# A change to a kernel

A Trainium2 kernel in raw Bass. Each change is traced through the code before it is run; then its result is given, and at the end why.

## The inputs

From the reference program:

~~~python
kernel_name = 'mk_seq_postln_d4_jaxref_r8_ac17f0'
~~~

The reference program's inputs, by name, type and shape:

~~~text
L0_attn_x: float32 [8, 256, 128]
L0_attn_ig_w: float32 [8, 16, 16]
L0_attn_ig_b: float32 [8, 16]
L0_attn_ag_w: float32 [8, 16, 16]
L0_attn_ag_b: float32 [8, 16]
L0_attn_a_param: float32 [128]
L0_ffn_wqkv: float32 [2, 128, 1536]
L0_ffn_q_scale: float32 [2, 64]
L0_ffn_k_scale: float32 [2, 64]
L0_ffn_wo: float32 [2, 512, 128]
L0_ffn_ln_g: float32 [2, 128]
L0_ffn_ln_b: float32 [2, 128]
L0_ffn_w1: float32 [2, 128, 682]
L0_ffn_b1: float32 [2, 682]
L0_ffn_w2: float32 [2, 341, 128]
L0_ffn_b2: float32 [2, 128]
L1_attn_W_in: float32 [128, 512]
L1_attn_conv_w: float32 [256, 1, 4]
L1_attn_conv_b: float32 [256]
L1_attn_W_xproj: float32 [256, 33]
L1_attn_w_dt: float32 [256]
L1_attn_b_dt: float32 [256]
L1_attn_A_log: float32 [256, 16]
L1_attn_D_param: float32 [256]
L1_attn_W_out: float32 [256, 128]
L1_ffn_w_router: float32 [128, 32]
L1_ffn_w_gate: float32 [32, 128, 128]
L1_ffn_w_up: float32 [32, 128, 128]
L1_ffn_w_down: float32 [32, 128, 128]
L2_attn_la_wqs: float32 [16, 128, 64]
L2_attn_la_wks: float32 [16, 128, 64]
L2_attn_la_wvs: float32 [16, 128, 64]
L2_attn_la_pw: float32 [1024, 128]
L2_attn_la_pb: float32 [128]
L2_attn_la_g: float32 [128]
L2_attn_la_b: float32 [128]
L2_attn_lf_w1: float32 [128, 512]
L2_attn_lf_b1: float32 [512]
L2_attn_lf_w2: float32 [512, 128]
L2_attn_lf_b2: float32 [128]
L2_attn_lf_g: float32 [128]
L2_attn_lf_b: float32 [128]
L2_attn_sa_wqs: float32 [16, 128, 64]
L2_attn_sa_wks: float32 [16, 128, 64]
L2_attn_sa_wvs: float32 [16, 128, 64]
L2_attn_sa_pw: float32 [1024, 128]
L2_attn_sa_pb: float32 [128]
L2_attn_sa_g: float32 [128]
L2_attn_sa_b: float32 [128]
L2_attn_pf_w1: float32 [128, 512]
L2_attn_pf_b1: float32 [512]
L2_attn_pf_w2: float32 [512, 128]
L2_attn_pf_b2: float32 [128]
L2_attn_pf_g: float32 [128]
L2_attn_pf_b: float32 [128]
L2_ffn_router_w: float32 [8, 128]
L2_ffn_rg: float32 [8, 128, 512]
L2_ffn_ru: float32 [8, 128, 512]
L2_ffn_rd: float32 [8, 512, 128]
L2_ffn_sg: float32 [128, 1024]
L2_ffn_su: float32 [128, 1024]
L2_ffn_sd: float32 [1024, 128]
L3_attn_w_qkv: float32 [128, 384]
L3_attn_w_o: float32 [128, 128]
L3_attn_log_xi: float32 [16]
L3_ffn_weight: float32 [128, 128]
L3_ffn_alpha: float32 [1]
L3_ffn_bias: float32 [128]
~~~

## The kernel

This version passes the check below. Parts that the changes do not touch are left out, as marked.

~~~python
from collections import namedtuple
from contextlib import ExitStack
import numpy as np
import concourse.bass as bass
from concourse import mybir
F32 = mybir.dt.float32
I32 = mybir.dt.int32
U32 = mybir.dt.uint32
ALU = mybir.AluOpType
ACT = mybir.ActivationFunctionType
AX = mybir.AxisListType
P = 128
B, L, D = 8, 256, 128
T = B * L
NT = T // P
TPB = L // P
EPS = 1e-5
NEG = -1e30
WIN, LH, LDH = 64, 8, 64
INNER = LH * LDH
# ... lines 21 to 29 left out
AH, ADK, NL, DI = 16, 64, 32, 512
# ... lines 31 to 35 left out
        self.sem, self.per = sem, per
    def at(self, i, c):
        return i * self.per + c + 1
# ... lines 39 to 42 left out
def open_stage(nc, pool, spec):
    signals = {}
    for sem, word in zip(pool, spec.split(), strict=False):
        name, per = word.split(":")
        nc.sync.sem_inc(sem, 1)
        signals[name] = Signal(sem, int(per))
    assert len(signals) == len(spec.split())
    nc.all_engine_barrier()
    return group(**signals)
def close_stage(nc, pool):
    nc.all_engine_barrier(sems_to_clear=range(pool[0].num, pool[0].num + len(pool)))
def tables():
# ... lines 55 to 57 left out
    inv = (f(1.0) / f(10000.0) ** (half / f(LDH))).astype(f)
# ... lines 59 to 64 left out
    rope = np.stack([np.cos(fr) * sc, np.sin(fr) * sc * sign, np.cos(fr) / sc, np.sin(fr) / sc * sign], 1)
# ... lines 66 to 84 left out
    at, off = {}, 0
    for n, a in tables().items():
        at[n] = (off, a.shape[1])
# ... lines 88 to 90 left out
def norm_dve(dve, s, n, i, y, turned=True):
    if n.in_psum:
        dve.wait_ge(s.y_ready.sem, s.y_ready.at(i, 1))
    for t in range(TPB):
        last = dve.bn_stats(n.st[:, t, :], y[:, t, :])
    last.then_inc(s.stats.sem, 1)
    dve.wait_ge(s.stats.sem, s.stats.at(i, 1))
    dve.wait_ge(s.rstd.sem, s.rstd.at(i, 0))
    settle(dve, s)
    for t in range(TPB):
        last = dve.bn_aggr(n.mv[:, t, :], n.st[:, t, :])
    last.then_inc(s.agg.sem, 1)
    dve.wait_ge(s.rstd.sem, s.rstd.at(i, 1))
    if turned:
        dve.wait_ge(s.xnT_ready.sem, s.xnT_ready.at(i, 0))
    if n.keep:
        dve.wait_ge(s.kept.sem, s.kept.at(i, 0))
    for t in range(TPB):
        last = dve.tensor_scalar(n.xn[:, t, :], y[:, t, :], n.mv[:, t, 0:1], n.rstd[:, t:t + 1],
                                 ALU.subtract, ALU.mult)
    last.then_inc(s.xn_ready.sem, 1)
# ... lines 112 to 122 left out
def norm_pe(pe, s, n, i, psT):
    pe.wait_ge(s.xn_ready.sem, s.xn_ready.at(i, 1))
    for t in range(TPB):
        last = pe.transpose(psT[:, t * P:(t + 1) * P], n.xn[:, t, :], n.ident)
    last.then_inc(s.xnT_ready.sem, 1)
def norm_act(act, s, i, psT, dst, scale=1.0, bias=0.0):
    act.wait_ge(s.xnT_ready.sem, s.xnT_ready.at(i, 1))
    settle(act, s)
    act.activation(dst, psT, ACT.Identity, scale=scale, bias=bias).then_inc(s.x_updated.sem, 1)
def norm_buffers(ctx, nc, net, keep=False, in_psum=True):
# ... lines 133 to 136 left out
def stage_load(nc, net, io):
    s = open_stage(nc, net.pool, "xT_ps:4 xT_done:4 zero:1 in16:1 const:1")
    with nc.Block() as block:
# ... lines 140 to 164 left out
        def _(act):
            for dst, src in net.loads_act:
                act.dma_start(dst, src).then_inc(net.ld_moe, 16)
            for g in range(4):
                act.wait_ge(s.xT_ps.sem, s.xT_ps.at(0, g + 1))
                act.activation(net.xT[:, g * 512:(g + 1) * 512], net.bank[g][:, :], ACT.Copy).then_inc(s.xT_done.sem, 1)
# ... lines 171 to 179 left out
def stage_recurrence(nc, net, io):
    with ExitStack() as ctx:
# ... lines 182 to 193 left out
        with nc.Block() as block:
# ... lines 195 to 204 left out
            def _(pool):
# ... lines 206 to 214 left out
                with pool.Fori(0, B) as i:
                    pool.wait_ge(s.z_used.sem, s.z_used.at(i, 0))
                    pool.tensor_copy(z[:, :], gx[:, bass.ds(i * L, L)]).then_inc(s.z_ready.sem, 1)
                    norm_pool(pool, s, n, i)
            @block.tensor
            def _(pe):
# ... lines 221 to 226 left out
                with pe.Fori(0, B) as i:
# ... lines 228 to 231 left out
                    last.then_inc(s.y_ready.sem, 1)
# ... lines 233 to 257 left out
            def _(dve):
                v = s.v
                dve.wait_ge(s.soft.sem, s.soft.at(0, 3))
                dve.scalar_tensor_tensor(t2[:, :], ap_[:, :], 0.0, t1[:, :], ALU.max, ALU.add).then_inc(v.sem, 1)
# ... lines 262 to 265 left out
                dve.tensor_tensor(gx[:, :], gx[:, :], net.xT[:, :], ALU.mult).then_inc(v.sem, 1)
                dve.wait_ge(s.decay2.sem, s.decay2.at(0, 1))
                dve.tensor_scalar(m[:, :], m[:, :], -1.0, 1.0, ALU.mult, ALU.add).then_inc(v.sem, 1)
# ... lines 269 to 271 left out
                dve.tensor_tensor_scan(p[:, :], a[:, :], first[:, :], 0.0, ALU.mult, ALU.add).then_inc(v.sem, 1)
# ... lines 273 to 281 left out
                dve.tensor_tensor_scan(ga[:, :], later[:, :], gx[:, :], 0.0, ALU.mult, ALU.add).then_inc(v.sem, 1)
# ... lines 283 to 285 left out
                dve.tensor_tensor(gx[:, :], gx[:, :], net.xT[:, :], ALU.add).then_inc(s.h_ready.sem, 1)
# ... lines 287 to 290 left out
HPG = 4
# ... lines 292 to 295 left out
def attend_buffers(ctx, nc, net, H, dv, scale_by, mask_q, maskT, ring, out, tail):
    sb = lambda name, shape: ctx.enter_context(nc.sbuf_tensor(net.name(name), shape, F32))
    sb16 = lambda name, shape: ctx.enter_context(nc.sbuf_tensor(net.name(name), shape, mybir.dt.bfloat16))
    R = H // HPG
# ... lines 300 to 343 left out
def shifted_pe(pe, s, a, net, i, n, tail, q_at, k_at):
# ... lines 345 to 347 left out
    before = a.first["shifted"] + n - len(a.ring) - a.first["tail"]
# ... lines 349 to 353 left out
    heads = [r + a.R * m for m in range(HPG)]
# ... lines 355 to 382 left out
def normalise_dve(dve, s, a, i, o, o_read):
# ... lines 384 to 386 left out
    for (lo, hi), of in zip(units, out, strict=True):
        last = dve.reciprocal(a.inv[:, lo:hi], of[:, :, a.dv])
    last.then_inc(s.row_inv.sem, 1)
    dve.wait_ge(s.row_inv.sem, s.row_inv.at(i, 1))
    dve.wait_ge(o_read.sem, o_read.at(i, 0))
# ... lines 392 to 404 stand in the diff
        CH = INNER // P
        a = attend_buffers(ctx, nc, net, LH, LDH, QK_SCALE, net.tab("lmask").rearrange("p (t k) -> p t k", t=TPB), net.lmask16,
                           ring=(2, 3, 4), out=(5, 6, 7), tail=3)
        hT = sb("hT", [P, L])
        qsb = sb("scales", [P, 2, LDH])
        rope = sb("rope", [P, TPB, 4, LDH])
        NQ = 2 * TPB
        sq, rc, rs = (sb(n, [P, 2, INNER]) for n in ("squares", "rot_cos", "rot_sin"))
        rot = sb("rotated", [P, NQ, INNER])
        ss, rn = sb("sum_sq", [P, NQ, LH]), sb("inv_norm", [P, NQ, LH])
# ... lines 415 to 421 stand in the diff
        ident = net.tab("ident")
        tab4 = net.tab("rope").rearrange("p (t c d) -> p t c d", t=TPB, c=4)
        heads = lambda ap: ap.rearrange("p (h d) -> p h d", d=LDH)
        over_heads = lambda ap: ap.unsqueeze(1).to_broadcast([P, LH, ap.shape[1]])
        HF = LDH // 2
        ITEM = {("q", 0): 0, ("k", 0): 1, ("v", 0): 2, ("q", 1): 3, ("k", 1): 4, ("v", 1): 5, "turned": 6}
        qk_item = lambda m: ITEM["qk"[m % 2], m // 2]
        front_bank = lambda n: net.bank[n % 2]
        with nc.Block() as block:
# ... lines 431 to 436 left out
            def _(pool):
# ... lines 438 to 440 left out
                pool.memset(kT[:, :, :, :], 0.0).then_inc(s.clear.sem, 1)
                pool.wait_ge(net.ld_s, net.ld_s_count)
                for j in range(2):
                    qb = lambda x: x.unsqueeze(1).to_broadcast([P, TPB, x.shape[1]])
                    pool.tensor_tensor(rope[:, :, 2 * j, :], tab4[:, :, 2 * j, :], qb(qsb[:, j, :]), ALU.mult)
                    pool.tensor_tensor(rope[:, :, 2 * j + 1, 0:HF], tab4[:, :, 2 * j + 1, 0:HF], qb(qsb[:, j, HF:LDH]), ALU.mult)
                    last = pool.tensor_tensor(rope[:, :, 2 * j + 1, HF:LDH], tab4[:, :, 2 * j + 1, HF:LDH], qb(qsb[:, j, 0:HF]), ALU.mult)
                last.then_inc(s.tables.sem, 1)
                with pool.Fori(0, B) as i:
                    pool.wait_ge(s.front_ps.sem, s.front_ps.at(i, 0))
# ... lines 451 to 459 stand in the diff
                w = net.wqkv[l]
                def project(i, n):
                    t, j = n // 3, n % 3
                    if n < 2:
                        pe.wait_ge(s.qkT.sem, s.qkT.at(i, 0))
                    elif (n - 2) % 3 == 2:
                        pe.wait_ge(s.v_ready.sem, s.v_ready.at(i, (n - 2) // 3 + 1))
                    else:
                        m = 2 * ((n - 2) // 3) + (n - 2) % 3
                        pe.wait_ge(s.squared.sem, s.squared.at(i, m + 1))
                        pe.wait_ge(s.sind.sem, s.sind.at(i, m + 1))
                    pe.wait_ge(s.h_built.sem, s.h_built.at(i, 1))
                    pe.matmul(front_bank(n)[:, :], hT[:, t * P:(t + 1) * P], w[:, j * INNER:(j + 1) * INNER], start=True, stop=True)\
                        .then_inc(s.front_ps.sem, 1)
                def turn(i):
                    for m in range(NQ):
                        n = ITEM["turned"] + m
                        if m == 0:
                            pe.wait_ge(s.squared.sem, s.squared.at(i, 4))
                            pe.wait_ge(s.sind.sem, s.sind.at(i, 4))
# ... lines 480 to 483 left out
                        pe.wait_ge(s.roped.sem, s.roped.at(i, m + 1))
                        for c in range(CH):
                            last = pe.transpose(front_bank(n)[:, c * P:(c + 1) * P], rot[:, m, c * P:(c + 1) * P], ident)
                        last.then_inc(s.front_ps.sem, 1)
                row = lambda h: slice(LDH * (h % 2), LDH * (h % 2) + LDH)
                q16_at = lambda h, at, w: q16[row(h), h // 2, at:at + w]
                k16_at = lambda h, at, w: k16[row(h), h // 2, at:at + w]
                def front(i, p):
                    for n in range(6):
                        project(i, n)
                    turn(i)
# ... lines 495 to 508 stand in the diff
                        if ahead and n in (1, 2, 3, 4):
                            project(i + 1, n + 1)
                    if ahead:
                        turn(i + 1)
                        pe.wait_ge(s.qkT.sem, s.qkT.at(i + 1, NQ))
                    for h in range(LH):
# ... lines 515 to 520 stand in the diff
                        to = tail_bank(pe, s, a, i, t, not ahead)
                        pe.wait_ge(s.o_ready.sem, s.o_ready.at(i, 1))
                        for c in range(CH):
                            last = pe.transpose(to[:, c * P:(c + 1) * P], o[:, t, c * P:(c + 1) * P], ident)
                        last.then_inc(s.oT_ps.sem, 1)
                    to = tail_bank(pe, s, a, i, 2, not ahead)
                    pe.wait_ge(s.oT_ready.sem, s.oT_ready.at(i, 2))
# ... lines 528 to 534 stand in the diff
                def shift(i):
                    act.wait_ge(s.front_ps.sem, s.front_ps.at(i, 0))
                    act.activation(hT[0:D // 2, :], src[0:D // 2, bass.ds(i * L, L)], ACT.Copy)
                    act.activation(hT[D // 2:D, 1:L], src[D // 2:D, bass.ds(i * L, L - 1)], ACT.Copy).then_inc(s.h_built.sem, 1)
                def square(i, m):
                    n = qk_item(m)
                    act.wait_ge(s.front_ps.sem, s.front_ps.at(i, n + 1))
                    act.wait_ge(s.sums.sem, s.sums.at(i, max(0, m - 1)))
                    act.activation(sq[:, m % 2, :], front_bank(n)[:, :], ACT.Square).then_inc(s.squared.sem, 1)
                def copy_v(i, p, t):
                    n = ITEM["v", t]
                    act.wait_ge(s.front_ps.sem, s.front_ps.at(i, n + 1))
                    act.activation(v[:, p, t, :, 0:LDH], heads(front_bank(n)[:, :]), ACT.Copy).then_inc(s.v_ready.sem, 1)
                def copy_qk(i):
                    for m in range(NQ):
                        t, j = m // 2, m % 2
                        n = ITEM["turned"] + m
                        act.wait_ge(s.front_ps.sem, s.front_ps.at(i, n + 1))
                        of = front_bank(n)[:, :].rearrange("p (c t) -> p c t", t=P)
                        tok = slice(t * P, (t + 1) * P)
                        if j == 0:
                            act.activation(q16[:, :, tok], of, ACT.Copy)
                            act.activation(qT[:, :, tok], of, ACT.Copy).then_inc(s.qkT.sem, 1)
                        else:
                            act.activation(k16[:, :, tok], of, ACT.Copy)
                            act.activation(kT[0:LDH, 0, :, tok], of[0:LDH], ACT.Copy)
                            act.activation(kT[LDH:P, 1, :, tok], of[LDH:P], ACT.Copy).then_inc(s.qkT.sem, 1)
                def front(i, p):
                    shift(i)
                    square(i, 0)
                    square(i, 1)
                    copy_v(i, p, 0)
                    square(i, 2)
# ... lines 568 to 579 stand in the diff
                            (lambda: copy_v(i + 1, 1 - p, 0), lambda: square(i + 1, 2), lambda: square(i + 1, 3),
# ... lines 581 to 627 stand in the diff
def prefixed(prefix, spec):
    return " ".join(prefix + w for w in spec.split()) + " "
def stage_gated_mlp(nc, net, io, l, x, final):
    with ExitStack() as ctx:
# ... lines 632 to 636 left out
        s = open_stage(nc, net.pool, "h_clear:1 h_built:1 ag_ps:6 gelu:3 u_ready:3 mlp_ps:1 sum1:1 sum2:1 "
# ... lines 638 to 641 left out
        with nc.Block() as block:
# ... lines 643 to 650 left out
            def _(act):
                act.wait_ge(net.ld_w, net.w_ready)
                act.wait_ge(s.h_clear.sem, s.h_clear.at(0, 1))
                with act.Fori(0, B) as i:
                    act.wait_ge(s.y_ready.sem, s.y_ready.at(i, 0))
                    act.activation(hT[0:D // 2, :], x[0:D // 2, bass.ds(i * L, L)], ACT.Copy)
                    act.activation(hT[D // 2:D, 1:L], x[D // 2:D, bass.ds(i * L, L - 1)], ACT.Copy).then_inc(s.h_built.sem, 1)
# ... lines 658 to 666 left out
            def _(pe):
                pe.wait_ge(net.ld_w, net.w_ready)
                with pe.Fori(0, B) as i:
                    pe.wait_ge(s.h_built.sem, s.h_built.at(i, 1))
# ... lines 671 to 675 left out
                    last.then_inc(s.y_ready.sem, 1)
# ... lines 677 to 687 left out
                    if final:
# ... lines 689 to 691 left out
                        last.then_inc(f.y_ready.sem, 1)
                        norm_pe(pe, f, nf, i, bank[1][:, 0:L])
            @block.vector
            def _(dve):
                dve.wait_ge(net.ld_w, net.w_ready)
                y = bank[0][:, 0:L].rearrange("p (t d) -> p t d", d=D)
                with dve.Fori(0, B) as i:
                    norm_dve(dve, s, n, i, y)
                    for c, (at, w) in enumerate(HCH):
                        dve.wait_ge(s.gelu.sem, s.gelu.at(i, c + 1))
                        dve.wait_ge(s.mlp_ps.sem, s.mlp_ps.at(i, 0))
                        dve.scalar_tensor_tensor(u[0:w, c, :], bank[2 + c][0:w, 0:L], sm("b1a", l)[0:w, c:c + 1], gate[0:w, c, :],
                                                 ALU.add, ALU.mult).then_inc(s.u_ready.sem, 1)
# ... lines 705 to 708 left out
                    if final:
                        dve.wait_ge(s.sum1.sem, s.sum1.at(i, 1))
                        dve.wait_ge(f.y_ready.sem, f.y_ready.at(i, 0))
                        dve.tensor_tensor(z[:, :], z1[:, :], net.xT[:, bass.ds(i * L, L)], ALU.add).then_inc(s.sum2.sem, 1)
                        norm_dve(dve, f, nf, i, y)
    close_stage(nc, net.pool)
def stage_scan_inputs(nc, net, io, xc, sz):
    with ExitStack() as ctx:
# ... lines 717 to 720 left out
        with nc.Block() as block:
            @block.gpsimd
            def _(pool):
                pool.memset(xp[:, :, :], 0.0).then_inc(s.clear.sem, 1)
# ... lines 725 to 734 left out
            def _(act):
                act.wait_ge(s.clear.sem, s.clear.at(0, 1))
                with act.Fori(0, B) as i:
# ... lines 738 to 741 left out
                    for c in range(2):
                        act.wait_ge(s.xz.sem, s.xz.at(i, c + 3))
                        act.activation(sz[:, c, bass.ds(i * L, L)], net.bank[2 + c][:, 0:L], ACT.Silu).then_inc(s.sz_ready.sem, 1)
                    for c in range(2):
                        act.wait_ge(s.taps.sem, s.taps.at(i, 4 * c + 4))
                        act.activation(xc[:, c, bass.ds(i * L, L)], acc[:, c, :], ACT.Silu).then_inc(s.xc_ready.sem, 1)
# ... lines 748 to 764 left out
def stage_scan(nc, net, io, xc, sz):
    with ExitStack() as ctx:
        sb = lambda name, shape: ctx.enter_context(nc.sbuf_tensor(net.name(name), shape, F32))
        R = 4
# ... lines 769 to 778 left out
        both = lambda ap: ap.unsqueeze(1).to_broadcast([P, 2, L])
        with nc.Block() as block:
            @block.gpsimd
            def _(pool):
                pool.memset(dA[:, :, :, :], 0.0).then_inc(s.clear.sem, 1)
                with pool.Fori(0, B) as i:
                    pool.wait_ge(s.y_ready.sem, s.y_ready.at(i, 0))
                    settle(pool, s)
                    pool.tensor_copy(xs[:, :], net.xT[:, bass.ds(i * L, L)]).then_inc(s.xs_ready.sem, 1)
                    norm_pool(pool, s, n, i)
            @block.tensor
            def _(pe):
                pe.wait_ge(net.ld_w, net.w_ready)
                with pe.Fori(0, B) as i:
# ... lines 793 to 824 left out
                    last.then_inc(s.y_ready.sem, 1)
                    norm_pe(pe, s, n, i, bank[7][:, L:2 * L])
            @block.scalar
            def _(act):
                act.wait_ge(net.ld_w, net.w_ready)
                act.wait_ge(s.clear.sem, s.clear.at(0, 1))
# ... lines 831 to 923 left out
def stage_switch_experts(nc, net, io):
    with ExitStack() as ctx:
# ... lines 926 to 928 left out
        top, tot, inv, gate, index, acc, pos, slot, kept = (sb(k, [P, NT]) for k in (
# ... lines 930 to 1064 left out
def stage_mha(nc, net, w, mask, src, dst, load=()):
    with ExitStack() as ctx:
# ... lines 1067 to 1076 left out
        S, A = sb("prob", [P, AH, NL]), sb("probT", [P, 2, HW])
        top, tot, inv = sb("top", [P, AH]), sb("total", [P, AH]), sb("inv", [P, AH])
# ... lines 1079 to 1328 left out
def stage_top2_experts(nc, net, io):
    with ExitStack() as ctx:
# ... lines 1331 to 1333 left out
        (top, tot, inv, p1, p2, i1, i2, acc1, acc2, pos, slot, kept, ms, rms) = (sb(k, [P, NT]) for k in (
            "top", "total", "inv", "p1", "p2", "index1", "index2", "acc1", "acc2", "pos", "slot", "kept", "mean_sq", "rms"))
        scatter, gather = sb("scatter", [P, 2, NT], I32), sb("gather", [P, 2, NT], I32)
        sq = sb("square", [P, D])
# ... lines 1338 to 1357 left out
        with nc.Block() as block:
# ... lines 1359 to 1367 left out
            def _(pe):
# ... lines 1369 to 1392 left out
                with pe.Fori(0, B) as i:
# ... lines 1394 to 1405 left out
                    last.then_inc(s.y_ready.sem, 1)
# ... lines 1407 to 1415 left out
            def _(act):
                for t in range(NT):
                    act.activation(sq[:, :], net.x_tok[:, t * P:(t + 1) * P], ACT.Square, accum_out=ms[:, t:t + 1]).then_inc(s.squares.sem, 1)
# ... lines 1419 to 1432 left out
                with act.Fori(0, B) as i:
                    act.wait_ge(s.y_ready.sem, s.y_ready.at(i, 0))
                    act.activation(xs[:, :], net.xT[:, bass.ds(i * L, L)], ACT.Copy).then_inc(s.xs_ready.sem, 1)
# ... lines 1436 to 1441 left out
            def _(dve):
# ... lines 1443 to 1448 left out
                dve.tensor_scalar(ms[:, :], ms[:, :], 1.0 / D, float(np.finfo(np.float32).eps), ALU.mult, ALU.add).then_inc(s.mean.sem, 1)
# ... lines 1450 to 1487 left out
                with dve.Fori(0, B) as i:
                    for c in range(SC):
                        dve.wait_ge(s.s_silu.sem, s.s_silu.at(i, c + 1))
                        dve.wait_ge(s.su_ps.sem, s.su_ps.at(i, c + 1))
                        dve.wait_ge(s.y_ready.sem, s.y_ready.at(i, 0))
                        dve.tensor_tensor(shid[:, c, :], sgate[:, c % 2, :], bank[2 + c % 2][:, 0:L], ALU.mult).then_inc(s.s_hid.sem, 1)
                    dve.wait_ge(s.y_ready.sem, s.y_ready.at(i, 1))
# ... lines 1495 to 1500 left out
            def _(pool):
                pool.wait_ge(s.mean.sem, s.mean.at(0, 1))
                pool.tensor_tensor(rms[:, :], ms[:, :], net.neghalf[:, 0:NT], ALU.pow).then_inc(s.rms.sem, 1)
# ... lines 1504 to 1511 left out
                for k, to in enumerate((yg1, yg2)):
                    for t in range(NT):
                        pool.indirect_dma_start(to[:, t, :], None, net.slots_out[1],
                                                bass.IndirectOffsetOnAxis(ap=gather[:, k, t:t + 1], axis=0)).then_inc(fetched, 16)
# ... lines 1516 to 1527 left out
def stage_decayed_attention(nc, net, io):
    with ExitStack() as ctx:
# ... lines 1530 to 1546 left out
        front_bank = lambda k: bank[(0, 1, 5)[k % 3]]
        y_bank = bank[7]
        tiles = lambda k: net.tab(k).rearrange("p (t k) -> p t k", t=TPB)
        rcos, rsin = tiles("rcos"), tiles("rsin")
        with nc.Block() as block:
# ... lines 1552 to 1555 left out
            def _(pool):
                pool.memset(qk[:, :, :, :, :], 0.0).then_inc(s.clear.sem, 1)
                pool.memset(v[:, :, :, :, RDH:RDH + 1], 1.0)
                pool.memset(a.top_parts[:, :, :], 0.0)
                pool.memset(kT[:, :, :, :], 0.0).then_inc(s.clear.sem, 1)
# ... lines 1561 to 1563 left out
            def _(pe):
                pe.wait_ge(net.ld_w3, net.w3_ready)
                def project(i, p):
                    pe.wait_ge(s.qkT.sem, s.qkT.at(i, 0))
                    pe.wait_ge(s.xs_ready.sem, s.xs_ready.at(i, 1))
                    for t in range(TPB):
                        pe.matmul(front_bank(t)[:, 0:3 * D], xs[:, p, t * P:(t + 1) * P], net.w_qkv3[:, :], start=True, stop=True)\
                            .then_inc(s.front_ps.sem, 1)
                def turn(i):
                    for t in range(TPB):
# ... lines 1574 to 1576 left out
                        for j in range(2):
# ... lines 1578 to 1582 left out
                            last.then_inc(s.front_ps.sem, 1)
# ... lines 1584 to 1586 left out
                def front(i, p):
                    project(i, p)
                    turn(i)
                    pe.wait_ge(s.qkT.sem, s.qkT.at(i, 4))
# ... lines 1591 to 1597 stand in the diff
                    if ahead:
                        project(i + 1, 1 - p)
# ... lines 1600 to 1605 stand in the diff
                    for h in range(RH):
                        if ahead:
                            scores_pe(pe, s, a, net, i + 1, h, q16_at, k16_at)
                        mix_pe(pe, s, a, i, h, v_at)
                    if ahead:
                        top_pe(pe, s, a, net, i + 1)
                    to = tail_bank(pe, s, a, i, 0, not ahead)
                    pe.wait_ge(s.o_ready.sem, s.o_ready.at(i, 1))
                    for t in range(TPB):
                        last = pe.transpose(to[:, t * P:(t + 1) * P], o[:, t, :], ident)
                    last.then_inc(s.oT_ps.sem, 1)
                    pe.wait_ge(s.oT_ready.sem, s.oT_ready.at(i, 1))
                    pe.wait_ge(s.x_updated.sem, s.x_updated.at(i, 0))
                    for t in range(TPB):
                        tok = slice(t * P, (t + 1) * P)
# ... lines 1621 to 1628 stand in the diff
                act.activation(xi[:, :], xi[:, :], ACT.Exp, scale=-1.0).then_inc(s.rate0.sem, 1)
                act.wait_ge(s.clear.sem, s.clear.at(0, 2))
                def take(i, p):
                    act.activation(xs[:, p, :], net.xT[:, bass.ds(i * L, L)], ACT.Copy).then_inc(s.xs_ready.sem, 1)
                    act.wait_ge(s.front_ps.sem, s.front_ps.at(i, 0))
                    for t in range(TPB):
                        act.wait_ge(s.front_ps.sem, s.front_ps.at(i, t + 1))
                        src = front_bank(t)[:, 0:2 * D].rearrange("p (g y d) -> p g y d", y=HPG, d=RDH)
# ... lines 1637 to 1642 left out
                def copy_qk(i):
                    for t in range(TPB):
                        tok = slice(t * P, (t + 1) * P)
                        for j in range(2):
                            act.wait_ge(s.front_ps.sem, s.front_ps.at(i, 3 + 2 * t + j))
                            of = front_bank(2 + 2 * t + j)[:, :].rearrange("p (c t) -> p c t", t=P)
                            if j == 0:
                                act.activation(q16[:, :, tok], of, ACT.Copy)
                                last = act.activation(qT[:, :, tok], of, ACT.Copy)
                            else:
                                act.activation(k16[:, :, tok], of, ACT.Copy)
                                for y in range(HPG):
                                    row = slice(W * y, W * (y + 1))
                                    last = act.activation(kT[row, y, :, tok], of[row], ACT.Copy)
                            last.then_inc(s.qkT.sem, 1)
                def front(i, p):
# ... lines 1659 to 1677 stand in the diff
                dve.tensor_scalar(rate[:, :], xi[:, 1:RH:2], RDH ** 0.5, None, ALU.mult).then_inc(s.rate.sem, 1)
                dve.wait_ge(s.rate.sem, s.rate.at(0, 1))
                dve.wait_ge(s.clear.sem, s.clear.at(0, 1))
# ... lines 1681 to 1683 left out
                    dve.tensor_scalar(qk[:, t, 1, 1:RH:2, RDH], rate[:, :], pos, None, ALU.mult)
                    dve.memset(qk[:, t, 0, 1:RH:2, RDH], 1.0)
                    last = dve.memset(qk[:, t, 1, 1:RH:2, RDH + 1], 1.0)
# ... lines 1687 to 1692 stand in the diff
                        dve.wait_ge(s.v_ready.sem, s.v_ready.at(i, t + 1))
                        src = front_bank(t)[:, 0:2 * D].rearrange("p (g y e x) -> p g y e x", g=8, y=HPG, x=2)
                        ev, od = src[:, :, 2:4, :, 0], src[:, :, 2:4, :, 1]
                        cos, sin = (x[:, t, :].unsqueeze(1).unsqueeze(1).to_broadcast([P, 8, 2, HR]) for x in (rcos, rsin))
                        dve.wait_ge(s.wide.sem, s.wide.at(i, t))
                        dve.tensor_tensor(prod[:, 0, :, :, :], ev, cos, ALU.mult)
                        dve.tensor_tensor(prod[:, 1, :, :, :], od, sin, ALU.mult)
                        dve.tensor_tensor(prod[:, 2, :, :, :], ev, sin, ALU.mult)
                        dve.tensor_tensor(prod[:, 3, :, :, :], od, cos, ALU.mult).then_inc(s.products.sem, 1)
                        dve.wait_ge(s.products.sem, s.products.at(i, t + 1))
                        dst = qk[:, t, :, :, 0:RDH].rearrange("p j h (e x) -> p (j h) e x", x=2).rearrange("p (g y) e x -> p g y e x", y=HPG)
# ... lines 1704 to 1715 stand in the diff
        sb = lambda name, shape: ctx.enter_context(nc.sbuf_tensor(net.name(name), shape, F32))
        n = norm_buffers(ctx, nc, net, keep=True)
        w, pos, neg, mag, wT = (sb(k, [P, P]) for k in ("weight", "above", "below", "magnitude", "ternaryT"))
        xs = sb("xs", [P, L])
        part_sum, delta, mdelta, alpha, bias = sb("abs_sum", [P, 1]), sb("delta", [P, 1]), sb("minus_delta", [P, 1]), sb("alpha", [P, 1]), sb("bias", [1, D])
        s = open_stage(nc, net.pool, "mag:1 v:8 mean_ps:1 tern:1 wT_ps:1 wT:1 xs_ready:1 " + NORM)
        bank, ident = net.bank, net.tab("ident")
        with nc.Block() as block:
            @block.sync
            def _(sp):
# ... lines 1726 to 1728 left out
                sp.wait_ge(s.kept.sem, s.kept.at(B - 1, 1))
# ... lines 1730 to 1736 left out
            def _(act):
# ... lines 1738 to 1741 left out
                with act.Fori(0, B) as i:
                    act.wait_ge(s.y_ready.sem, s.y_ready.at(i, 0))
                    act.activation(xs[:, :], net.xT[:, bass.ds(i * L, L)], ACT.Copy).then_inc(s.xs_ready.sem, 1)
            @block.tensor
            def _(pe):
# ... lines 1747 to 1751 left out
                with pe.Fori(0, B) as i:
# ... lines 1753 to 1759 left out
                    last.then_inc(s.y_ready.sem, 1)
# ... lines 1761 to 1776 left out
def network(nc, io, out, upto=11):
    at, width = table_layout()
    with ExitStack() as ctx:
        sb = lambda name, shape: ctx.enter_context(nc.sbuf_tensor(name, shape, F32))
        net = Shared()
        net.count = 0
# ... lines 1783 to 1785 left out
        net.name = name
        net.tabs = sb("tabs", [P, width])
        net.tab = lambda n: net.tabs[:, at[n][0]:at[n][0] + at[n][1]]
        net.xT, net.x_tok = sb("xT", [P, T]), sb("x_tok", [P, T])
        net.neghalf, net.half, net.eps = sb("neghalf", [P, 64]), sb("half", [P, 64]), sb("eps", [P, 64])
        net.ident16, net.lmask16, net.cmask16 = (ctx.enter_context(nc.sbuf_tensor(k, [P, w], mybir.dt.bfloat16)) for k, w in (
            ("ident16", P), ("lmask16", L + P), ("cmask16", L + P)))
        net.pick16 = ctx.enter_context(nc.sbuf_tensor("pick16", [P, PART], mybir.dt.bfloat16))
        net.bank = [ctx.enter_context(nc.psum_tensor(f"bank{k}", [P, 512], F32)) for k in range(8)]
        sem = lambda name: ctx.enter_context(nc.semaphore(name))
        net.ld_x, net.ld_w, net.ld_moe, net.ld_a, net.out_done = (sem(n) for n in ("ld_x", "ld_w", "ld_moe", "ld_a", "out_done"))
        net.pool = [sem(f"stage_signal_{k}") for k in range(60)]
        net.loads_sp, net.loads_act = [], []
        net.ld_s, net.ld_s_count = sem("ld_s"), 0
        net.xw = sb("x_work", [P, T])
# ... lines 1801 to 1810 left out
        net.small = lambda key, l: small[key, l][:, :]
        net.w_in, net.w_out, net.w_xproj = sb("w_in", [P, 2 * DIN]), sb("w_out", [P, 2, D]), sb("w_xproj", [P, 2, XP])
        net.conv_w, net.conv_b, net.w_dt = sb("conv_w", [P, 2, NCONV]), sb("conv_b", [P, 2]), sb("w_dt", [1, DIN])
        net.b_dt, net.a_log, net.d_par = sb("b_dt", [P, 2]), sb("a_log", [P, 2, NS]), sb("d_par", [P, 2])
# ... lines 1815 to 1821 left out
        net.w_router = sb("w_router", [P, E1])
        net.loads_sp.append((net.w_router[:, :], io["L1_ffn_w_router"]))
        net.moe_w = [sb(f"moe_w{k}", [P, E1, P]) for k in range(3)]
        net.loads_act = [(net.moe_w[k][:, :, :], io[nm].rearrange("e h f -> h e f"))
                         for k, nm in enumerate(("L1_ffn_w_gate", "L1_ffn_w_up", "L1_ffn_w_down"))]
        net.moved, net.stored, net.fetched, net.rows_in, net.zeroed = (sem(k) for k in ("moved", "stored", "fetched", "rows_in", "zeroed"))
        net.slots = [nc.dram_tensor(f"slots{k}", [SLOTS + (k + 1) * T, D], F32, kind="Internal").ap() for k in range(2)]
        net.slots_out = [nc.dram_tensor(f"slots_out{k}", [SLOTS, D], F32, kind="Internal").ap() for k in range(2)]
        net.zero = sb("zero", [P, 512])
        net.loads2, net.loads3 = [], []
        net.ld_w2, net.ld_w3, net.moved2, net.fetched2, net.ld_xi, net.ld_t = (
            sem(k) for k in ("ld_w2", "ld_w3", "moved2", "fetched2", "ld_xi", "ld_t"))
        net.stored2 = [sem(f"stored2_{k}") for k in range(2)]
        net.zero_ready = 16 * 2 * (SLOTS // 512)
        first_layer = ExitStack()
        fb = lambda name, shape: first_layer.enter_context(nc.sbuf_tensor(name, shape, F32))
        net.wqkv = [fb(f"wqkv{l}", [P, 3 * INNER]) for l in range(DEPTH)]
        net.wo = [fb(f"wo{l}", [P, INNER // P, D]) for l in range(DEPTH)]
# ... lines 1840 to 1842 left out
        net.w1 = [fb(f"w1_{l}", [P, 2 * HID]) for l in range(DEPTH)]
        net.w2 = [fb(f"w2_{l}", [P, len(HCH), D]) for l in range(DEPTH)]
# ... lines 1845 to 1848 left out
        net.w_ready = 16 * len(net.loads_sp)
# ... lines 1850 to 1861 left out
        net.router2, net.sg, net.su, net.sd = sb("router2", [P, E2]), sb("sg", [P, IS]), sb("su", [P, IS]), sb("sd", [P, IS // P, D])
        net.w_qkv3, net.w_o3 = sb("w_qkv3", [P, 3 * D]), sb("w_o3", [P, D])
# ... lines 1864 to 1871 left out
        if upto >= 8:
# ... lines 1873 to 1875 left out
            back = lambda ap: ap.rearrange("p (j s) -> p s j", j=NL)
# ... lines 1877 to 1889 left out
        stage_store(nc, net, out, net.xw if upto in (2,3,4) else net.xT)
# ... lines 1891 to 1909 left out
    net.loads2 = [(a, b, net.ld_w2) for a, b in net.loads2]
    net.w2_ready = 16 * len(net.loads2)
    f = "L2_ffn_"
    flat = lambda k: net.moe_w[k][:, :, :].rearrange("p e f -> p (e f)").rearrange("p (e i) -> p e i", e=E2)
    net.loads3 = [(flat(0), io[f + "rg"].rearrange("e h i -> h e i")), (flat(1), io[f + "ru"].rearrange("e h i -> h e i")),
                  (net.moe_w[2][:, :, :], io[f + "rd"].rearrange("e (c p) d -> p (e c) d", p=P)),
                  (net.router2[:, :], io[f + "router_w"].rearrange("e h -> h e")),
                  (net.sg[:, :], io[f + "sg"]), (net.su[:, :], io[f + "su"]),
                  (net.sd[:, :, :], io[f + "sd"].rearrange("(c p) d -> p c d", p=P)),
                  (net.w_qkv3[:, :], io["L3_attn_w_qkv"]), (net.w_o3[:, :], io["L3_attn_w_o"])]
    net.loads3 = [(a, b, net.ld_w3) for a, b in net.loads3]
    net.w3_ready = 16 * len(net.loads3)
# ... lines 1922 to 1957 left out
~~~

## The check

Each version is built for the chip and then run in the instruction-level simulator with its race detector on. The run must end, and the outputs must be finite and agree with the reference within bounds. A version can fail by a data race, a semaphore race, a deadlock, NaN or inf, wrong values, a read of memory that it has not written, or a refusal by the build. The simulator fills memory that was never written with NaN and refuses most reads of bytes that still belong to an earlier tile.

## Change 1, to the kernel above

~~~diff
--- before.py
+++ after.py
@@ -392,13 +392,6 @@
     for (lo, hi), of in zip(units, out, strict=True):
         last = dve.tensor_tensor(o[:, lo:hi, :], of[:, :, 0:a.dv], a.inv[:, lo:hi].unsqueeze(2).to_broadcast([P, hi - lo, a.dv]), ALU.mult)
     last.then_inc(s.o_ready.sem, 1)
-def batches_ahead(eng, front, both, back):
-    front(0, 0)
-    with eng.Fori(0, B // 2 - 1) as j:
-        both(2 * j + 1, 1)
-        both(2 * j + 2, 0)
-    both(B - 1, 1)
-    back(B - 1, 1)
 def stage_local_attention(nc, net, io, l, src, dst):
     with ExitStack() as ctx:
         sb = lambda name, shape: ctx.enter_context(nc.sbuf_tensor(net.name(name), shape, F32))
@@ -415,7 +408,7 @@
         qT, kT, v = sb("qT", [P, CH, L]), sb("kT", [P, 2, CH, L]), sb("v", [P, 2, TPB, LH, LDH + 1])
         q16, k16 = (ctx.enter_context(nc.sbuf_tensor(net.name(n), [P, CH, L], mybir.dt.bfloat16)) for n in ("q16", "k16"))
         o, oT = sb("o", [P, TPB, INNER]), sb("oT", [P, CH, L])
-        s = open_stage(nc, net.pool, "clear:1 tables:1 h_built:1 front_ps:10 squared:4 sums:4 clipped:1 inv:1 cosd:4 sind:4 added:4 roped:4 "
+        s = open_stage(nc, net.pool, "clear:1 tables:1 h_built:1 front_ps:10 squared:4 sums:4 clipped:4 inv:4 cosd:4 sind:4 added:4 roped:4 "
                        "qkT:4 v_ready:2 oT_ps:2 oT_ready:2 y_ready:1 x_updated:1 " + attend_spec(LH))
         tail = [s.oT_ready, s.oT_ready, s.x_updated]
         tail_at = [a.ring[(a.first["tail"] + k) % len(a.ring)] for k in range(3)]
@@ -451,9 +444,8 @@
                     for m in range(NQ):
                         pool.wait_ge(s.sind.sem, s.sind.at(i, m + 1))
                         pool.tensor_tensor(rot[:, m, :], rc[:, m % 2, :], rs[:, m % 2, :], ALU.add).then_inc(s.added.sem, 1)
-                    pool.wait_ge(s.clipped.sem, s.clipped.at(i, 1))
-                    pool.tensor_tensor(rn[:, :, :], ss[:, :, :], net.neghalf[:, 0:NQ * LH].rearrange("p (m h) -> p m h", m=NQ), ALU.pow)\
-                        .then_inc(s.inv.sem, 1)
+                        pool.wait_ge(s.clipped.sem, s.clipped.at(i, m + 1))
+                        pool.tensor_tensor(rn[:, m, :], ss[:, m, :], net.neghalf[:, 0:LH], ALU.pow).then_inc(s.inv.sem, 1)
             @block.tensor
             def _(pe):
                 pe.wait_ge(net.ld_w, net.w_ready)
@@ -495,14 +487,13 @@
                     pe.wait_ge(s.qkT.sem, s.qkT.at(i, NQ))
                     for h in range(LH):
                         scores_pe(pe, s, a, net, i, h, q16_at, k16_at)
+                    project(i + 1, 0)
+                    project(i + 1, 1)
                     top_pe(pe, s, a, net, i)
                 def run(i, p, ahead):
                     q_at = lambda h, at, w: qT[:, h // 2, at:at + w]
                     k_at = lambda h, at, w: kT[:, h % 2, h // 2, at:at + w]
                     v_at = lambda kb, h: v[:, p, kb, h, :]
-                    if ahead:
-                        project(i + 1, 0)
-                        project(i + 1, 1)
                     pe.wait_ge(s.v_ready.sem, s.v_ready.at(i, TPB))
                     for n in range(6):
                         shifted_pe(pe, s, a, net, i, n, tail, q_at, k_at)
@@ -515,6 +506,9 @@
                         if ahead:
                             scores_pe(pe, s, a, net, i + 1, h, q16_at, k16_at)
                         mix_pe(pe, s, a, i, h, v_at)
+                    if ahead == 2:
+                        project(i + 2, 0)
+                        project(i + 2, 1)
                     if ahead:
                         top_pe(pe, s, a, net, i + 1)
                     for t in range(TPB):
@@ -528,7 +522,12 @@
                     for c in range(CH):
                         last = pe.matmul(to[:, 0:L], net.wo[l][:, c, :], oT[:, c, :], start=(c == 0), stop=(c == CH - 1))
                     last.then_inc(s.y_ready.sem, 1)
-                batches_ahead(pe, front, lambda i, p: run(i - 1, 1 - p, True), lambda i, p: run(i, p, False))
+                front(0, 0)
+                with pe.Fori(0, B // 2 - 1) as j:
+                    run(2 * j, 0, 2)
+                    run(2 * j + 1, 1, 2)
+                run(B - 2, 0, 1)
+                run(B - 1, 1, 0)
             @block.scalar
             def _(act):
                 act.wait_ge(s.clear.sem, s.clear.at(0, 1))
@@ -568,12 +567,11 @@
                     square(i, 3)
                     copy_v(i, p, 1)
                     copy_qk(i)
+                    shift(i + 1)
                     top_row_act(act, s, a, i)
+                    square(i + 1, 0)
+                    square(i + 1, 1)
                 def run(i, p, ahead):
-                    if ahead:
-                        shift(i + 1)
-                        square(i + 1, 0)
-                        square(i + 1, 1)
                     for n in range(6):
                         exp_act(act, s, a, i, n)
                         if ahead and n in (1, 2, 3, 4):
@@ -581,47 +579,72 @@
                              lambda: copy_v(i + 1, 1 - p, 1))[n - 1]()
                     if ahead:
                         copy_qk(i + 1)
+                    if ahead == 2:
+                        shift(i + 2)
+                    if ahead:
                         top_row_act(act, s, a, i + 1)
+                    if ahead == 2:
+                        square(i + 2, 0)
+                        square(i + 2, 1)
                     act.wait_ge(s.y_ready.sem, s.y_ready.at(i, 0))
                     for t in range(TPB):
                         act.wait_ge(s.oT_ps.sem, s.oT_ps.at(i, t + 1))
                         act.activation(oT[:, :, t * P:(t + 1) * P], tail_at[t][:, :].rearrange("p (c t) -> p c t", t=P), ACT.Copy)\
                             .then_inc(s.oT_ready.sem, 1)
-                batches_ahead(act, front, lambda i, p: run(i - 1, 1 - p, True), lambda i, p: run(i, p, False))
+                front(0, 0)
+                with act.Fori(0, B // 2 - 1) as j:
+                    run(2 * j, 0, 2)
+                    run(2 * j + 1, 1, 2)
+                run(B - 2, 0, 1)
+                run(B - 1, 1, 0)
             @block.vector
             def _(dve):
                 dve.wait_ge(s.tables.sem, s.tables.at(0, 1))
-                def front(i, p):
-                    dve.wait_ge(s.inv.sem, s.inv.at(i, 0))
+                def rotate(i, m):
+                    t, j = m // 2, m % 2
+                    n = qk_item(m)
+                    dve.wait_ge(s.front_ps.sem, s.front_ps.at(i, n + 1))
+                    dve.wait_ge(s.squared.sem, s.squared.at(i, m + 1))
+                    dve.wait_ge(s.added.sem, s.added.at(i, max(0, m - 1)))
+                    of = heads(front_bank(n)[:, :])
+                    dve.tensor_tensor(heads(rc[:, m % 2, :]), of, over_heads(rope[:, t, 2 * j, :]), ALU.mult).then_inc(s.cosd.sem, 1)
+                    sin = heads(rs[:, m % 2, :])
+                    dve.tensor_tensor(sin[:, :, 0:HF], of[:, :, HF:LDH], over_heads(rope[:, t, 2 * j + 1, 0:HF]), ALU.mult)
+                    dve.tensor_tensor(sin[:, :, HF:LDH], of[:, :, 0:HF], over_heads(rope[:, t, 2 * j + 1, HF:LDH]), ALU.mult)\
+                        .then_inc(s.sind.sem, 1)
+                    dve.tensor_reduce(ss[:, m, :], heads(sq[:, m % 2, :]), AX.X, ALU.add).then_inc(s.sums.sem, 1)
+                    dve.wait_ge(s.sums.sem, s.sums.at(i, m + 1))
+                    dve.tensor_scalar(ss[:, m, :], ss[:, m, :], 1e-24, None, ALU.max).then_inc(s.clipped.sem, 1)
+                def finish(i):
                     for m in range(NQ):
-                        t, j = m // 2, m % 2
-                        n = qk_item(m)
-                        dve.wait_ge(s.front_ps.sem, s.front_ps.at(i, n + 1))
-                        dve.wait_ge(s.squared.sem, s.squared.at(i, m + 1))
-                        dve.wait_ge(s.added.sem, s.added.at(i, max(0, m - 1)))
-                        of = heads(front_bank(n)[:, :])
-                        dve.tensor_tensor(heads(rc[:, m % 2, :]), of, over_heads(rope[:, t, 2 * j, :]), ALU.mult).then_inc(s.cosd.sem, 1)
-                        sin = heads(rs[:, m % 2, :])
-                        dve.tensor_tensor(sin[:, :, 0:HF], of[:, :, HF:LDH], over_heads(rope[:, t, 2 * j + 1, 0:HF]), ALU.mult)
-                        dve.tensor_tensor(sin[:, :, HF:LDH], of[:, :, 0:HF], over_heads(rope[:, t, 2 * j + 1, HF:LDH]), ALU.mult)\
-                            .then_inc(s.sind.sem, 1)
-                        dve.tensor_reduce(ss[:, m, :], heads(sq[:, m % 2, :]), AX.X, ALU.add).then_inc(s.sums.sem, 1)
-                    dve.wait_ge(s.sums.sem, s.sums.at(i, NQ))
-                    dve.tensor_scalar(ss[:, :, :], ss[:, :, :], 1e-24, None, ALU.max).then_inc(s.clipped.sem, 1)
-                    dve.wait_ge(s.inv.sem, s.inv.at(i, 1))
-                    for m in range(NQ):
-                        dve.wait_ge(s.added.sem, s.added.at(i, m + 1))
+                        dve.wait_ge(s.inv.sem, s.inv.at(i, m + 1))
                         r = heads(rot[:, m, :])
                         dve.tensor_tensor(r, r, rn[:, m, :].unsqueeze(2).to_broadcast([P, LH, LDH]), ALU.mult).then_inc(s.roped.sem, 1)
                     scores_dve(dve, s, a, net, i)
+                def front(i, p):
+                    for m in range(NQ):
+                        rotate(i, m)
+                    finish(i)
+                    rotate(i + 1, 0)
+                    rotate(i + 1, 1)
                 def run(i, p, ahead):
                     if ahead:
-                        front(i + 1, 1 - p)
+                        rotate(i + 1, 2)
+                        rotate(i + 1, 3)
+                        finish(i + 1)
                     normalise_dve(dve, s, a, i, o[:, :, :].rearrange("p t (h d) -> p (t h) d", h=LH), s.oT_ps)
+                    if ahead == 2:
+                        rotate(i + 2, 0)
+                        rotate(i + 2, 1)
                     dve.wait_ge(s.y_ready.sem, s.y_ready.at(i, 1))
                     dve.tensor_tensor(dst[:, bass.ds(i * L, L)], tail_at[2][:, 0:L], src[:, bass.ds(i * L, L)], ALU.add)\
                         .then_inc(s.x_updated.sem, 1)
-                batches_ahead(dve, front, lambda i, p: run(i - 1, 1 - p, True), lambda i, p: run(i, p, False))
+                front(0, 0)
+                with dve.Fori(0, B // 2 - 1) as j:
+                    run(2 * j, 0, 2)
+                    run(2 * j + 1, 1, 2)
+                run(B - 2, 0, 1)
+                run(B - 1, 1, 0)
     close_stage(nc, net.pool)
 def part(s, prefix):
     return group(**{k[len(prefix):]: v for k, v in s._asdict().items() if k.startswith(prefix)})
@@ -1591,7 +1614,7 @@
                     for h in range(RH):
                         scores_pe(pe, s, a, net, i, h, q16_at, k16_at)
                     top_pe(pe, s, a, net, i)
-                def run(i, p, ahead):
+                def run(i, p, ahead, behind):
                     q_at = lambda h, at, w: qT[:, h // HPG, at:at + w]
                     k_at = lambda h, at, w: kT[:, h % HPG, h // HPG, at:at + w]
                     v_at = lambda kb, h: v[:, p, kb, h, :]
@@ -1600,6 +1623,8 @@
                     pe.wait_ge(s.v_ready.sem, s.v_ready.at(i, TPB))
                     for k in range(3 * a.R):
                         shifted_pe(pe, s, a, net, i, k, tail, q_at, k_at)
+                        if behind and k == 5:
+                            norm_pe(pe, s, n, i - 1, y_bank[:, L:2 * L])
                     if ahead:
                         turn(i + 1)
                         pe.wait_ge(s.qkT.sem, s.qkT.at(i + 1, 4))
@@ -1621,8 +1646,13 @@
                         pe.matmul(y_bank[:, tok], oT[:, tok], net.w_o3[:, :], start=True, stop=False)
                         last = pe.matmul(y_bank[:, tok], xs[:, p, tok], ident, start=False, stop=True)
                     last.then_inc(s.y_ready.sem, 1)
-                    norm_pe(pe, s, n, i, y_bank[:, L:2 * L])
-                batches_ahead(pe, front, lambda i, p: run(i - 1, 1 - p, True), lambda i, p: run(i, p, False))
+                front(0, 0)
+                run(0, 0, True, False)
+                with pe.Fori(0, B // 2 - 1) as j:
+                    run(2 * j + 1, 1, True, True)
+                    run(2 * j + 2, 0, True, True)
+                run(B - 1, 1, False, True)
+                norm_pe(pe, s, n, B - 1, y_bank[:, L:2 * L])
             @block.scalar
             def _(act):
                 act.wait_ge(net.ld_xi, 16)
@@ -1659,19 +1689,27 @@
                     take(i, p)
                     copy_qk(i)
                     top_row_act(act, s, a, i)
-                def run(i, p, ahead):
+                def run(i, p, ahead, behind):
                     if ahead:
+                        act.wait_ge(s.y_ready.sem, s.y_ready.at(i, 0))
                         take(i + 1, 1 - p)
                     for k in range(3 * a.R):
                         exp_act(act, s, a, i, k)
+                        if behind and k == 5:
+                            norm_act(act, s, i - 1, y_bank[:, L:2 * L], net.xT[:, bass.ds((i - 1) * L, L)])
                     if ahead:
                         copy_qk(i + 1)
                         top_row_act(act, s, a, i + 1)
                     act.wait_ge(s.oT_ps.sem, s.oT_ps.at(i, 1))
                     act.wait_ge(s.y_ready.sem, s.y_ready.at(i, 0))
                     act.activation(oT[:, :], tail_at[:, 0:L], ACT.Copy).then_inc(s.oT_ready.sem, 1)
-                    norm_act(act, s, i, y_bank[:, L:2 * L], net.xT[:, bass.ds(i * L, L)])
-                batches_ahead(act, front, lambda i, p: run(i - 1, 1 - p, True), lambda i, p: run(i, p, False))
+                front(0, 0)
+                run(0, 0, True, False)
+                with act.Fori(0, B // 2 - 1) as j:
+                    run(2 * j + 1, 1, True, True)
+                    run(2 * j + 2, 0, True, True)
+                run(B - 1, 1, False, True)
+                norm_act(act, s, B - 1, y_bank[:, L:2 * L], net.xT[:, (B - 1) * L:B * L])
             @block.vector
             def _(dve):
                 dve.wait_ge(s.rate0.sem, s.rate0.at(0, 1))
@@ -1687,6 +1725,7 @@
                 last.then_inc(s.decay.sem, 1)
                 dve.wait_ge(s.decay.sem, s.decay.at(0, 1))
                 HR = RDH // 2
+                y = y_bank[:, 0:L].rearrange("p (t d) -> p t d", d=D)
                 def front(i, p):
                     dve.wait_ge(s.front_ps.sem, s.front_ps.at(i, 0))
                     for t in range(TPB):
@@ -1704,12 +1743,19 @@
                         dve.tensor_tensor(dst[:, :, 2:4, :, 0], prod[:, 0, :, :, :], prod[:, 1, :, :, :], ALU.subtract)
                         dve.tensor_tensor(dst[:, :, 2:4, :, 1], prod[:, 2, :, :, :], prod[:, 3, :, :, :], ALU.add).then_inc(s.wide.sem, 1)
                     scores_dve(dve, s, a, net, i)
-                def run(i, p, ahead):
+                def run(i, p, ahead, behind):
+                    if behind:
+                        norm_dve(dve, s, n, i - 1, y)
                     if ahead:
                         front(i + 1, 1 - p)
                     normalise_dve(dve, s, a, i, o[:, :, :].rearrange("p t (h d) -> p (t h) d", h=RH), s.oT_ps)
-                    norm_dve(dve, s, n, i, y_bank[:, 0:L].rearrange("p (t d) -> p t d", d=D))
-                batches_ahead(dve, front, lambda i, p: run(i - 1, 1 - p, True), lambda i, p: run(i, p, False))
+                front(0, 0)
+                run(0, 0, True, False)
+                with dve.Fori(0, B // 2 - 1) as j:
+                    run(2 * j + 1, 1, True, True)
+                    run(2 * j + 2, 0, True, True)
+                run(B - 1, 1, False, True)
+                norm_dve(dve, s, n, B - 1, y)
     close_stage(nc, net.pool)
 def stage_ternary(nc, net, io, out):
     with ExitStack() as ctx:
~~~

### Trace

1. Hunks in order.
- `batches_ahead` is deleted.
- Local attention spec: `clipped:1 inv:1` become `clipped:4 inv:4`; the number of words stays the same.
- Pool: one `pow` per `m`, on `ss[:, m, :]`, `rn[:, m, :]`, `neghalf[:, 0:LH]`.
- PE: `project(·,0)` and `project(·,1)` (banks 0, 1, buffer `hT`) move to before `top_pe`, one batch earlier.
- ACT: `shift` and `square(·,0/1)` move one batch earlier.
- DVE: `front` splits into `rotate` and `finish`; the wait on `added.at(i, m + 1)` is dropped.
- Local loops: `front(0,0)`, `run(2j)`, `run(2j+1)`, then `run(6,0,1)`, `run(7,1,0)`.
- Decayed attention: the norm of batch i-1 moves into `run(i)` on PE, ACT and DVE (bank 7, `xT`), with a new ACT wait on `y_ready`.

2. Loop counts, B=8. `Fori(0, 3)` runs local batches 0..5 with `ahead` 2, then 6 with 1 and 7 with 0. `front` prepares batch 0 and half of 1. `run(5)` starts half of 7, `run(6)` finishes 7. Each batch has items 0..9 once, so `front_ps` gets 10 per batch. `v` parity: `run(2j)` reads `v[:, 0]` and fills `v[:, 1]`; `front` filled 0. In decayed, runs are 0; 1..6; 7, and norms are 0..6 in runs 1..7 and 7 at the end. `not ahead` is False for 1 and 2.

3. Does early `project(i+2, 0)` overwrite a live bank? It waits `qkT.at(i+2, 0)` = 4(i+2)+1, which is all copies of batch i+1 (the offset of one comes from `open_stage`). Items 8 and 9, the last in banks 0 and 1, are therefore read. Ring banks are 2, 3, 4 and out banks 5, 6, 7, so scores, mixes and tails lie elsewhere as far as printed. Closed by that wait.

4. Is `hT` overwritten while read? `shift(i+2)` waits `front_ps.at(i+2, 0)` = 10(i+2)+1, so every projection and turn of i+1 has completed. `project` waits `h_built.at(i+2, 1)`. It reads column block i+2 of `src`, while the DVE add touches block i of `dst`, so even an in-place pair would not overlap.

5. Could the new order cycle? First trip: ACT does `copy_qk(0)`, `shift(1)`, then `top_row_act(0)`. PE does scores, `project(1,0)`, `project(1,1)`, `top_pe(0)`. The projections need only `shift(1)`, which precedes the ACT wait on top. DVE does `scores_dve(0)` before `rotate(1,0)`, and `square(1,0)` follows top on ACT; PE needs nothing from that rotate before `top_pe`. Middle trip i=2: PE mixes 2, projects 4, tops 3; ACT has done exps 0..5, `copy_qk(3)`, `shift(4)`. DVE does `finish(3)`, normalise 2, `rotate(4,0/1)`, then waits `y_ready.at(2,1)`. PE needs `o_ready` for the tails, given before the rotate, and ACT issues `square(4,1)` before its own `oT_ps` waits. Last: `run(7)` has none of this. No cycle.

6. Next run's projections: `project(i+1, 2)` needs `squared` 1 and `sind` 1 of i+1, produced in the preceding run. n=3 needs m=1, also done. n=4 needs `v_ready` 1, copied after exp 1. n=5 needs `sind` 3, from `rotate(i+1, 2)` at the head of DVE's run, whose inputs are item 3 and the square after exp 2. `rotate` 3 uses item 4 and the square after exp 3. Progress holds. The delayed `x_updated(i)` now follows `rotate(i+2, 1)`; that needs only items already issued in PE's same run.

7. Buffers `sq`, `rc`, `rs`. `square(i+2, 0/1)` wait `sums.at(i+2, 0)`, all four sums of i+1. `rotate(i+2, 0/1)` wait `added.at(i+2, 0)`, all adds of i+1. m=2 waits `added.at(i, 1)`, m=3 `at(i, 2)`: the reader of the same half. DVE reads a bank only after `squared` at m+1, so ACT and DVE do not meet in one bank here; the other square reads the other bank.

8. Was the dropped `added` wait needed? DVE now reads `rot[:, m, :]` after `inv.at(i, m + 1)`. Pool issues add m, then `pow` m with the inc. The Trainium skill's GPSIMD page says a core starts N+1 once its share of N is done, and completion needs all cores drained; so the `pow`'s completion covers the add. The page's warning concerns a Pool instruction reading another core's partitions; here the `pow` reads DVE's `ss`, ordered by `clipped`. The gap closes.

9. `ss` and `rn` reuse. `rotate(i+1, 0)` rewrites `ss[:, 0]` after `finish(i)` waited `inv` 4. The reduce and the in-place max are separated by `sums.at(i, m + 1)`. Pool rewrites `rn` and `rot` only past `front_ps.at(i, 0)`, which follows the transposes, which follow `roped`. The removed `inv.at(i, 0)` wait is covered by `finish`. Shapes: [128, 8] on all three operands; `neghalf` has 64 columns, and all are SBUF, legal for Pool.

10. Decayed, bank 7. Does y(i) overwrite y(i-1) before its norm? PE waits `x_updated.at(i, 0)`, that is i norms; `norm_act(i-1)` runs in ACT `run(i)` after exp 5, before oT copying. DVE's bank read finishes before `xn_ready`, which `norm_pe` awaits, and ACT reads after `xnT_ready`. Does the out bank share 7? Its definition is left out; 32 units of 9 values make 288, one bank. No printed line uses 7 otherwise.

11. Decayed cycles. 3·R with 16 heads and HPG 4 is 12, so `k == 5` is reached. PE waits xn(i-1), which DVE makes first in `run(i)`, needing `xnT_ready.at(i-1, 0)` from the previous run. `shifted_pe` 5 needs earlier exps only; `exp_act` 5 precedes `norm_act`, and `shifted_pe` 5 precedes `norm_pe`. The Pool norm lines are left out; its inputs follow the same batch order.

12. `xs` parity. `take(i+1, 1-p)` overwrites what y(i-1) reads as residual. Previously the norm on ACT ordered this; now `act.wait_ge(s.y_ready.sem, s.y_ready.at(i, 0))` does, requiring y(i-1) complete. For i=0 it passes on the offset. `norm_act` writes `xT` block i-1 while `take` reads i+1, so they are disjoint. `v[1-p]` is guarded by `front_ps`, issued after mix i-1.

13. Remaining: all six printed `batches_ahead` calls are replaced. `y` is defined before its uses in DVE. Expressions `(i - 1) * L` with i=2j+1 resemble the former ones.

14. Weighing: every moved access has a counted wait. The riskiest is the read of `rot` without `added`, closed by the `inv` increment behind the add on the same Pool queue; second is `xs`, closed by the new `y_ready` wait. The forecast is a pass, with residual doubt on left-out helper bank choices.

Verdict before the run: it passes the check (chance of passing: 84 in 100).

### Result

The version passed the check.

## Why change 1 passed

A near version failed with a data race:

~~~text
RaceCondition: Single-core race (core 0)
READ(xs_258) without proper synchronization with prior op WRITE(xs_258) which is Activation instruction #1601, but this READ is only synchronized with Activation instructions through #1600.
Prior Instruction I-10965 : ACT Activation out=[dt.float32@xs_258_set:[[512, 128], [1, 256]]] in=[dt.float32@xT_set:R[Activation_tmp_10963][[2048, 128], [1, 256]], 0, 1, 0] func=ActivationFunctionType.Copy  update:S[stage_signal_4]++1
[cut]
~~~

From that version to this one:

~~~diff
--- before.py
+++ after.py
@@ -1692,4 +1692,5 @@
                 def run(i, p, ahead, behind):
                     if ahead:
+                        act.wait_ge(s.y_ready.sem, s.y_ready.at(i, 0))
                         take(i + 1, 1 - p)
                     for k in range(3 * a.R):
~~~

The easiest place to break is `xs` in decayed attention. In `run(i)` ACT issues `take(i + 1, 1 - p)`, which overwrites the half that PE reads as residual of batch i-1: `pe.matmul(y_bank[:, tok], xs[:, p, tok], ident, start=False, stop=True)`. In the old kernel `norm_act` for i-1 closed the preceding run. Its wait on `xnT_ready` follows `xn_ready`, statistics and `y_ready`, so y(i-1) was complete before the next `take`. The change moves that norm behind `k == 5`, after the `take`.

The added line `act.wait_ge(s.y_ready.sem, s.y_ready.at(i, 0))` replaces it. The value is i + 1, the opening 1 plus i batches, so batch i-1 has finished reading. ACT's earlier wait in `run(i - 1)` reaches only y(i-2), and the `oT` copy precedes y(i-1).

The near version differs by that line alone. Its message names the ACT Copy from `xT` into `xs` as the write, unordered with an `xs` read. The part of the message shown does not name the reader. Of the two printed PE reads of `xs`, the one in `project` waits on `xs_ready` for its own batch's copy, so the residual matmul is the one left unordered with the later copy. The deciding rule comes from the code's semaphore counts and the message: a double-buffered half that one engine reads and another refills may be refilled only after a wait that covers its last reader. Behaviour on a chip was not run.

The trace in hindsight. The forecast was right. Step 12 decided it: it names the norm on ACT as the old protection, `y_ready.at(i, 0)` as the replacement, and the half `1-p`. Recounted: six `batches_ahead` calls, `front_ps` 10 per batch, `y_ready.at(i, 0)` = i + 1, 12 exps, 288 values. Steps 3, 10 and 11 rested partly on left-out lines: the helpers' banks, the out bank against bank 7, and the Pool norm lines. The pass settles those doubts for the checker. Step 8's cover of `rot` by the `inv` increment is also accepted there; on a chip it was not run.

To carry over. When an epilogue is deferred past the next batch's load into a two-half buffer, check which wait inside that epilogue also held back the refill, and that a wait counted to the old half's last reader now stands before the load.
